# A change to a kernel

A Trainium2 kernel in raw Bass. Each change is traced through the code before it is run; then its result is given, and at the end why.

## The kernel

This version passes the check below. Parts that the changes do not touch are left out, as marked.

~~~python
from contextlib import ExitStack
import concourse.bass as bass
from concourse import mybir
F32 = mybir.dt.float32
F32R = mybir.dt.float32r
BF16 = mybir.dt.bfloat16
I32 = mybir.dt.int32
U32 = mybir.dt.uint32
ALU = mybir.AluOpType
ACT = mybir.ActivationFunctionType
AX = mybir.AxisListType
P = 128
BATCH, SEQ, D = 4, 512, 256
TOK = BATCH * SEQ
NT = TOK // P
TPB = SEQ // P
KD = D // P
EPS = 1e-5
HP = 16
GH = 4
VW = 32
Q_TERMS = (0, 0, 0, 1, 1, 2)
K_TERMS = (0, 1, 2, 0, 1, 0)
ROWS = HP * len(Q_TERMS)
SHIFT = 2
SLOTS = 4
# ... lines 27 to 33 left out
class Link:
    def __init__(self, eng, sem):
        self.eng, self.sem, self.count = eng, sem, 0
# ... lines 37 to 40 left out
def scope(nc, ctx):
    def sb(name, shape, dt=F32):
        return ctx.enter_context(nc.sbuf_tensor(name, shape, dt))
    def ps(name, shape):
        return ctx.enter_context(nc.psum_tensor(name, shape, F32))
    def sem(name):
        return ctx.enter_context(nc.semaphore(name))
    return sb, ps, sem
class Norm:
    def __init__(self, sb, sem, name):
        self.stats, self.mv, self.dev = sb(f"st{name}", [P, NT, 6]), sb(f"mv{name}", [P, NT, 2]), sb(f"dev{name}", [P, NT])
        self.var_ready, self.dev_done, self.done = sem(f"var_ready{name}"), sem(f"dev_done{name}"), sem(f"done{name}")
def norm_stats(dve, link, ln, src, b):
    for t in range(b * TPB, (b + 1) * TPB):
        ins = dve.bn_stats(ln.stats[:, t, :], src[:, t, :])
    link(ins)
    for t in range(b * TPB, (b + 1) * TPB):
        ins = dve.bn_aggr(ln.mv[:, t, :], ln.stats[:, t, :])
# ... lines 59 to 63 left out
def norm_apply(dve, link, ln, src, dst, b):
# ... lines 65 to 67 left out
    for t in range(b * TPB, (b + 1) * TPB):
        dve.tensor_scalar(dst[:, t, :], src[:, t, :], ln.mv[:, t, 0:1], ln.dev[:, t:t + 1],
                          ALU.subtract, ALU.mult).then_inc(ln.done, 1)
def setup(nc, env, ins):
    with ExitStack() as ctx:
        sb, ps, sem = scope(nc, ctx)
# ... lines 74 to 76 left out
        def _(sp):
            sp.dma_start(env.X[:, :, :], ins["x"].rearrange("(t p) d -> p t d", p=P)).then_inc(env.x_loaded, 16)
        @block.gpsimd
        def _(pool):
# ... lines 81 to 90 left out
            pool.affine_select(out=env.sums[:, :], in_=env.sums[:, :], compare_op=ALU.not_equal, fill=1.0,
                               base=-HP, pattern=[[-VW, GH]], channel_multiplier=1)
# ... lines 93 to 106 left out
def project(nc, env, ins, lay, experts=None):
    L, hd, halves, gpb = lay.name, lay.hd, lay.halves, lay.gpb
    heads, width = lay.heads, lay.heads * HP
    with ExitStack() as ctx:
        sb, ps, sem = scope(nc, ctx)
# ... lines 112 to 114 left out
        W = {w: sb(f"w{w}{L}", [P, KD, width]) for w in "qkv"}
        bias = {w: sb(f"b{w}{L}", [P, halves]) for w in "qk"}
        bv = sb(f"bv{L}", [1, width])
        parts = sb(f"parts{L}", [P, 2, 3, SEQ], BF16)
        rest = sb(f"rest{L}", [P, 2, SEQ])
        ln = Norm(sb, sem, f"p{L}")
        YG = sb(f"YG{L}p", [P, GDEEP, D])
        tp = ps(f"tp{L}", [P, 2, SEQ])
        pv = ps(f"pv{L}", [P, 2, SEQ])
        pq = ps(f"pq{L}", [P, 2, SEQ])
        w_zero, w_loaded, ctx_loaded = sem(f"w_zero{L}"), sem(f"w_loaded{L}"), sem(f"ctx_loaded{L}")
        chain, va_ones, added = sem(f"chain{L}"), sem(f"va_ones{L}"), sem(f"added{L}p")
        gathered = [sem(f"gathered{i}p{L}") for i in range(GDEEP if experts else 0)]
        tp_ready, xnt_done = sem(f"tp_ready{L}"), sem(f"xnt_done{L}")
# ... lines 129 to 135 stand in the diff
        @block.sync
        def _(sp):
            sp.dma_start(ctxT[:, :, :], ins["ctxT"].rearrange("(k p) t -> p k t", p=P)).then_inc(ctx_loaded, 16)
            sp.wait_ge(w_zero, 1)
            for w in "qkv":
                src = ins[f"W{w}{L}"].rearrange("(k p) (h d) -> k p h d", p=P, d=hd)
                for k in range(KD):
                    dst = W[w][:, k, :].rearrange("p (h d) -> p h d", d=HP)[:, :, 0:hd]
                    sp.dma_start(dst, src[k]).then_inc(w_loaded, 16)
            for w in "qk":
                src = ins[f"b{w}{L}"]
                if hd == HP:
                    with nc.allow_non_contiguous_dma(reason="a small bias"):
                        sp.dma_start(bias[w][:, :], src.rearrange("(f p) -> p f", p=P)).then_inc(w_loaded, 16)
                else:
                    for h in range(heads):
                        with nc.allow_non_contiguous_dma(reason="a small bias"):
                            sp.dma_start(bias[w][HP * h:HP * h + hd, 0:1],
# ... lines 154 to 166 stand in the diff
            if hd != HP:
                for w in "qkv":
                    pool.memset(W[w][:, :, :], 0.0)
# ... lines 170 to 175 stand in the diff
            else:
                pool.wait_ge(ctx_loaded, 16)
                fill_slots(pool, env)
        @block.vector
        def _(dve):
            link = Link(dve, chain)
            dve.memset(env.VA[:, 0:lay.groups, :, :], 1.0).then_inc(va_ones, 1)
            def split(i):
                w, half, b = units[i]
# ... lines 185 to 187 left out
                dve.scalar_tensor_tensor(rest[:, i % 2, :], pq[:, i % 2, :], bias[w][:, half:half + 1],
                                         parts[:, i % 2, 0, :], ALU.add, ALU.subtract).then_inc(r1_done, 1)
                dve.wait_ge(p2_done, i + 1)
                dve.tensor_tensor(parts[:, i % 2, 2, :], rest[:, i % 2, :], parts[:, i % 2, 1, :],
                                  ALU.subtract).then_inc(p3_done, 1)
            for b in range(BATCH):
                if experts:
                    for n in range(b * TPB * experts.K, (b + 1) * TPB * experts.K):
                        add_gathered(dve, env, experts, YG, gathered, added, n)
                elif b == 0:
                    dve.wait_ge(env.x_loaded, 16)
                for half in range(halves):
                    split(b * halves + half)
                if experts:
                    dve.wait_ge(added, (b + 1) * TPB * experts.K)
# ... lines 203 to 205 left out
            norm_apply(dve, link, ln, env.X, XN, BATCH - 1)
            for i in range(n_k, len(units)):
                split(i)
        @block.scalar
        def _(act):
            act.wait_ge(va_ones, 1)
            for t in range(NT):
                act.wait_ge(v_ready, t + 1)
                b, kt = divmod(t, TPB)
                dst = env.VA[:, b * gpb:(b + 1) * gpb, kt, :].rearrange("p g (h c) -> p g h c", c=VW)
                src = pv[:, t % 2, 0:width].rearrange("p (g h c) -> p g h c", h=GH, c=HP)
                for g in range(gpb):
                    ins_ = act.copy(dst[:, g, :, 0:HP], src[:, g, :, :])
                ins_.then_inc(v_done, 1)
            def split(i):
# ... lines 221 to 227 stand in the diff
                act.copy(parts[:, i % 2, 1, :], rest[:, i % 2, :]).then_inc(p2_done, 1)
            def turned(b):
                for k in range(KD):
                    act.wait_ge(tp_ready, b * KD + k + 1)
                    act.copy(XNT[:, k, b * SEQ:(b + 1) * SEQ], tp[:, k, :]).then_inc(xnt_done, 1)
            for b in range(BATCH):
                for half in range(halves):
                    split(b * halves + half)
                norm_root(act, env, ln, b)
            turned(0)
            for b in range(BATCH):
                if b + 1 < BATCH:
                    turned(b + 1)
                for half in range(halves):
                    split(n_k + b * halves + half)
        @block.tensor
        def _(pe):
# ... lines 245 to 254 left out
            def unit(i):
                w, half, b = units[i]
# ... lines 257 to 259 left out
                for k in range(KD):
                    m = pe.matmul(pq[:, i % 2, :], W[w][:, k, half * P:(half + 1) * P],
                                  src[:, k, b * SEQ:(b + 1) * SEQ], start=(k == 0), stop=(k == KD - 1))
# ... lines 263 to 269 left out
                        m = pe.transpose(tp[:, k, j * P:(j + 1) * P], XN[:, b * TPB + j, k * P:(k + 1) * P],
                                         env.ident[:, :])
                    m.then_inc(tp_ready, 1)
            for i in range(n_k):
                unit(i)
            turn(0)
            for b in range(BATCH):
                if b + 1 < BATCH:
                    turn(b + 1)
# ... lines 279 to 290 stand in the diff
        NM = sb(f"NM{L}", [GH * TPB, 2, SHIFT, P], BF16)
        OSB = sb(f"OSB{L}", [P, 2, SEQ])
        RC, RX = sb(f"RC{L}", [P, 2, TPB, GH]), sb(f"RX{L}", [P, TPB, P])
        S1 = ps(f"S1{L}", [P, 2, SEQ])
# ... lines 295 to 305 stand in the diff
        def steps(eng, step):
            for c in range(SLOTS + 1):
                step(0, c)
            if NG > 2 * SLOTS:
                with eng.Fori(1, NG // SLOTS - 1) as r:
                    for c in range(1, 1 + SLOTS):
                        step(r, c)
            for c in range(1, SLOTS):
                step(NG // SLOTS - 1, c)
        def last(r, c, ahead):
# ... lines 316 to 348 stand in the diff
                pool.tensor_copy(VG[:, c % 2, :, :], env.VA[:, n, :, :]).then_inc(vg_ready, 1)
            steps(pool, step)
        @block.tensor
        def _(pe):
            def maxima(r, c, h, q):
                n, slot = r * SLOTS + c, c % SLOTS
                if h == 0 and q == 0:
                    pe.wait_ge(qk_loaded[slot], loads * (r + c // SLOTS + 1))
                i = n * GH * TPB + h * TPB + q
                wait(pe, max_done, i - 1)
                pe.matmul(S1[:, q % 2, :], QS[0:ROWS, slot, h, q * P:(q + 1) * P], KS[0:ROWS, slot, h, :],
                          start=True, stop=True).then_inc(s1_ready, 1)
            def turn(r, c):
                n = r * SLOTS + c
                pe.wait_ge(max_done, GH * TPB * (n + 1))
                wait(pe, on_done, n - 3)
                pe.transpose(MISC[0:GH * TPB, 0:P], M[:, c % 2, :], env.ident[:, :]).then_inc(mt_ready, 1)
            def scores(r, c, h, u):
                n, slot = r * SLOTS + c, c % SLOTS
                if h == 0 and u == 0:
                    pe.wait_ge(nm_loaded[slot], 16 * SHIFT * (r + c // SLOTS + 1))
                i = n * 2 * GH + h * 2 + u
                wait(pe, exp_done, i - 1)
                for j in range(2):
                    kt = 2 * u + j
                    m = pe.matmul(S2[:, u, j, :], KS[0:ROWS + SHIFT, slot, h, kt * P:(kt + 1) * P],
                                  QS[0:ROWS + SHIFT, slot, h, :], start=True, stop=True)
                m.then_inc(s2_ready, 1)
            def values(r, c, kt):
                n = r * SLOTS + c
                if kt == 0:
                    pe.wait_ge(exp_done, 2 * GH * (n + 1))
                    pe.wait_ge(vg_ready, n + 1)
                    wait(pe, osb_done, n)
                for h in range(GH):
                    m = pe.matmul(PV[VW * h:VW * (h + 1), :], VG[:, c % 2, kt, VW * h:VW * (h + 1)],
                                  PT[:, c % 2, h, kt, :], start=(kt == 0), stop=(kt == TPB - 1))
                if kt == TPB - 1:
                    m.then_inc(pv_ready, 1)
            def columns(r, c, turned):
                n = r * SLOTS + c
                pe.wait_ge(osb_done, n + 1)
                pe.wait_ge(nm_done, turned)
                wait(pe, on_done, n)
                for q in range(TPB):
                    m = pe.matmul(MISC[:, q * GH:(q + 1) * GH], OSB[:, c % 2, q * P:(q + 1) * P], env.sums[:, :],
                                  start=True, stop=True)
                m.then_inc(cols_ready, 1)
            def spread(r, c):
                n = r * SLOTS + c
                pe.wait_ge(rx_done, n + 1)
# ... lines 400 to 406 stand in the diff
                        maxima(0, c, h, q)
            turn(0, 0)
            def step(r, c):
                n = r * SLOTS + c
                least = n if isinstance(r, int) else 2
                for h in range(GH):
                    for u in range(2):
                        if not last(r, c, 2):
                            maxima(r, c + 2, h, 2 * u)
# ... lines 416 to 418 left out
                        if u == 0 and h >= 1 and least >= 1:
                            values(r, c - 1, h - 1)
# ... lines 421 to 424 left out
                if least >= 1:
                    values(r, c - 1, TPB - 1)
# ... lines 427 to 430 left out
            for kt in range(TPB):
                values(r, c, kt)
# ... lines 433 to 436 left out
        def _(act):
            def negate(r, c):
                n = r * SLOTS + c
                act.wait_ge(mt_ready, n + 1)
                if not (isinstance(r, int) and n < 2):
                    act.wait_ge(nm_loaded[(c - 2) % SLOTS], 16 * SHIFT * (r + (c - 2) // SLOTS + 1))
                act.activation(NM[:, c % 2, 0, :], MISC[0:GH * TPB, 0:P], ACT.Copy, scale=-1.0).then_inc(nm1_done, 1)
            def keep(r, c):
                n = r * SLOTS + c
                act.wait_ge(pv_ready, n + 1)
                wait(act, on_done, n - 1)
                act.copy(OSB[:, c % 2, :], PV[:, :]).then_inc(osb_done, 1)
            def widen(r, c):
# ... lines 450 to 452 left out
                act.copy(RX[:, :, :].rearrange("p q (h i) -> p q h i", i=VW),
                         RC[:, c % 2, :, :].unsqueeze(3).to_broadcast([P, TPB, GH, VW])).then_inc(rx_done, 1)
            negate(0, 0)
            def step(r, c):
                n = r * SLOTS + c
                least = n if isinstance(r, int) else 2
                wait(act, pv_ready, n - 1)
                for h in range(GH):
                    for u in range(2):
                        act.wait_ge(s2_ready, n * 2 * GH + h * 2 + u + 1)
                        act.activation(PT[:, c % 2, h, 2 * u:2 * u + 2, :], S2[:, u, :, :], ACT.Exp,
                                       scale=lay.scale).then_inc(exp_done, 1)
# ... lines 465 to 475 left out
        def _(dve):
            def maxima(r, c, h):
                n = r * SLOTS + c
                if h == 0:
                    wait(dve, mt_ready, n - 1)
                for q in range(TPB):
                    i = n * GH * TPB + h * TPB + q
                    dve.wait_ge(s1_ready, i + 1)
                    dve.tensor_reduce(M[:, c % 2, h * TPB + q:h * TPB + q + 1], S1[:, q % 2, :], AX.X,
                                      ALU.max).then_inc(max_done, 1)
            def negate(r, c):
                dve.wait_ge(nm1_done, r * SLOTS + c + 1)
                dve.scalar_tensor_tensor(NM[:, c % 2, 1, :], MISC[0:GH * TPB, 0:P], -1.0, NM[:, c % 2, 0, :],
                                         ALU.mult, ALU.subtract).then_inc(nm_done, 1)
            def invert(r, c):
# ... lines 491 to 493 left out
                dve.reciprocal(RC[:, c % 2, :, :], MISC[:, 0:TPB * GH].rearrange("p (q h) -> p q h", h=GH)).then_inc(rc_done, 1)
            def normalize(r, c):
                n = r * SLOTS + c
                dve.wait_ge(spread_ready, n + 1)
                dve.tensor_tensor(env.ON[:, n, :], OSB[:, c % 2, :], MISC[:, :], ALU.mult).then_inc(on_done, 1)
            for c in range(2):
                for h in range(GH):
                    maxima(0, c, h)
            negate(0, 0)
            def step(r, c):
                least = r * SLOTS + c if isinstance(r, int) else 3
                for h in range(GH):
# ... lines 506 to 518 left out
def pick(dve, link, env, w, E, K, logits, cut):
# ... lines 520 to 525 left out
    link(dve.tensor_tensor(w.lg[:, :, :], w.lg[:, :, :], w.red[:, :].unsqueeze(2).to_broadcast(wide), ALU.subtract))
def softmax_top(dve, link, env, w, E, K, floor):
# ... lines 528 to 532 left out
    link(dve.tensor_tensor(w.pr[:, :, :], w.ex[:, :, :], w.red2[:, :].unsqueeze(2).to_broadcast(wide), ALU.mult))
    for t in range(NT):
        ins = dve.max(w.top[:, t, :], w.pr[:, t, :])
    link(ins)
    for t in range(NT):
        ins = dve.max_index(w.idx[:, t, :], w.top[:, t, :], w.pr[:, t, :])
    link(ins)
    link(dve.tensor_copy(w.idf[:, :, :], w.idx[:, :, 0:K].rearrange("p t k -> p k t")))
    for k in range(K):
        ins = dve.tensor_tensor(w.hot[:, k, :, :], env.iota[:, 0:E].unsqueeze(1).to_broadcast(wide),
                                w.idf[:, k, :].unsqueeze(2).to_broadcast(wide), ALU.is_equal)
# ... lines 544 to 548 left out
    src, dst, d = w.all, w.tmp, 1
    while d < NT:
        if 2 * d >= NT:
            dst = w.run[:, 1:NT + 1, :]
        dve.tensor_copy(dst[:, 0:d, :], src[:, 0:d, :])
        link(dve.tensor_tensor(dst[:, d:NT, :], src[:, d:NT, :], src[:, 0:NT - d, :], ALU.add))
        src, dst, d = dst, w.pr if dst is w.tmp else w.tmp, 2 * d
class Work:
    pass
def routing_buffers(sb, L, E, K):
    w = Work()
    w.lg, w.ex, w.pr, w.all, w.tmp = (sb(f"{n}{L}", [P, NT, E]) for n in ("lg", "ex", "pr", "all", "tmp"))
    w.red, w.red2 = sb(f"red{L}", [P, NT]), sb(f"red2{L}", [P, NT])
    w.top, w.idx = sb(f"top{L}", [P, NT, 8]), sb(f"idx{L}", [P, NT, 8], U32)
    w.idf, w.hot = sb(f"idf{L}", [P, K, NT]), sb(f"hot{L}", [P, K, NT, E])
    w.run = sb(f"run{L}", [P, NT + 1, E])
# ... lines 565 to 591 stand in the diff
        ln1, ln2 = Norm(sb, sem, "r0"), Norm(sb, sem, "f0")
        w = routing_buffers(sb, "0", E0, K0)
        scaled = sem("scaled0r")
# ... lines 595 to 602 stand in the diff
        block = ctx.enter_context(nc.Block())
        @block.sync
        def _(sp):
            sp.dma_start(gamma[:, :], ins["gamma"].partition_broadcast(P)).then_inc(r_loaded, 16)
            sp.dma_start(beta[:, :], ins["beta"].partition_broadcast(P)).then_inc(r_loaded, 16)
            with nc.allow_non_contiguous_dma(reason="a small matrix"):
# ... lines 609 to 619 stand in the diff
                pool.tensor_tensor(Hn[:, t, :], XF[:, t, :], gamma[:, :], ALU.mult).then_inc(scaled, 1)
                pool.wait_ge(scaled, t + 1)
                pool.tensor_tensor(Hn[:, t, :], Hn[:, t, :], beta[:, :], ALU.add).then_inc(xf_done, 1)
            load_weights_low(pool, env.EW, 0, 0)
            pool.wait_ge(env.filled, FILLS)
            pool.wait_ge(xf_done, NT)
            pool.wait_ge(slots_done, 1)
            for t in range(NT):
                for k in range(K0):
                    pool.indirect_dma_start(
                        out=env.xs0[:, :], out_offset=bass.IndirectOffsetOnAxis(ap=into[:, k, t:t + 1], axis=0),
                        in_=Hn[:, t, :], in_offset=None, bounds_check=E0 * CAP0 - 1, oob_is_err=False,
                    ).then_inc(scattered, 16)
# ... lines 633 to 639 stand in the diff
                    for k in range(KD):
                        m = pe.matmul(lgp[:, t, :], XFT[:, k, t * P:(t + 1) * P], Wr[:, k, :],
                                      start=(k == 0), stop=(k == KD - 1))
                return m
            pe.wait_ge(t_loaded, 48)
            for b in range(BATCH):
                pe.wait_ge(ln2.done, (b + 1) * TPB)
                for n in range(b * KD, (b + 1) * KD):
                    if n >= 2:
                        pe.wait_ge(xft_done, n - 1)
# ... lines 650 to 655 left out
            router(BATCH - 1).then_inc(lg_ready, 1)
# ... lines 657 to 660 left out
        def _(act):
            for b in range(BATCH + 1):
                if b < BATCH:
# ... lines 664 to 666 left out
            act.wait_ge(t_loaded, 48)
            for n in range(BATCH * KD):
                t4, k = divmod(n, KD)
                act.wait_ge(tp_ready, n + 1)
                act.activation(XFT[:, k, t4 * SEQ:(t4 + 1) * SEQ], tp[:, n % 2, :], ACT.Identity,
# ... lines 672 to 677 left out
        def _(dve):
            link = Link(dve, chain)
            for b in range(BATCH + 2):
                if b < BATCH:
                    for t in range(b * TPB, (b + 1) * TPB):
                        dve.wait_ge(wo_ready, t + 1)
                        dve.tensor_tensor(env.X[:, t, :], po[:, t % 2, 0:D], env.X[:, t, :], ALU.add).then_inc(x_done, 1)
                    dve.wait_ge(x_done, (b + 1) * TPB)
                    norm_stats(dve, link, ln1, env.X, b)
                if 1 <= b <= BATCH:
# ... lines 688 to 703 left out
            link(dve.scalar_tensor_tensor(w.slot[:, :, :], w.idf[:, :, :], float(CAP0), w.rank[:, :, :],
                                          ALU.mult, ALU.add))
            link(dve.scalar_tensor_tensor(into[:, :, :], w.over[:, :, :], float(FAR), w.slot[:, :, :],
# ... lines 707 to 716 left out
STAGES = 3
class Weights:
    def __init__(self, sb, sem):
        FB = FF0 // P
        self.stage = sb("stage", [P, STAGES, WCH])
        self.w12 = [sb(f"w12{n}", [P, 2, KD, 2 * FF0], F32R) for n in "hl"]
        self.w3 = [sb(f"w3{n}", [P, 2, FB, D], F32R) for n in "hl"]
        self.staged = [sem(f"staged{i}") for i in range(STAGES)]
        self.high_done, self.low_done = sem("w_high_done"), sem("w_low_done")
    def part(self, low, s, c):
# ... lines 727 to 734 left out
def load_weights(sp, ins, ew, e, s):
    n12 = KD * 2 * FF0 // WCH
    for c in range(PIECES):
        if not isinstance(e, int) or piece_at(e, c) >= STAGES:
            sp.wait_ge(ew.low_done, piece_at(e, c) - STAGES + 1)
        if c < n12:
            k, f = divmod(c * WCH, 2 * FF0)
            src = ins["W12T"][e].rearrange("(k p) f -> k p f", p=P)[k, :, f:f + WCH]
            dst = ew.stage[:, c % STAGES, :]
        else:
            j = (c - n12) * WCH // D
            src = ins["W3T"][e].rearrange("(j p) d -> p j d", p=P)[:, j:j + WCH // D, :]
            dst = ew.stage[:, c % STAGES, :].rearrange("p (j d) -> p j d", d=D)
        sp.dma_start(dst, src).then_inc(ew.staged[c % STAGES], 16)
def load_weights_high(act, ew, e, s, pieces=range(PIECES)):
    for c in pieces:
        act.wait_ge(ew.staged[c % STAGES], 16 * (e * (PIECES // STAGES) + c // STAGES + 1))
        act.copy(ew.part(0, s, c), ew.stage[:, c % STAGES, :]).then_inc(ew.high_done, 1)
def load_weights_low(pool, ew, e, s):
    for c in range(PIECES):
        pool.wait_ge(ew.high_done, piece_at(e, c) + 1)
        pool.tensor_tensor(ew.part(1, s, c), ew.stage[:, c % STAGES, :], ew.part(0, s, c).bitcast(F32),
                           ALU.subtract).then_inc(ew.low_done, 1)
PASSES = ((0, 0), (0, 1), (1, 0))
def experts0(nc, env, ins):
# ... lines 760 to 765 left out
    with ExitStack() as ctx:
        sb, ps, sem = scope(nc, ctx)
        rows = env.ON[:, :, :].rearrange("p g t -> p (g t)")
# ... lines 769 to 773 left out
        G, U = ps("Gm0", [P, 2, SEQ]), ps("Um0", [P, 2, SEQ])
        TP, Y = ps("TPm0", [P, 2, SEQ]), ps("Ym0", [P, 2, SEQ])
# ... lines 776 to 791 left out
        def _(sp):
            def load(r, s):
                sp.dma_start(XS[:, s, :, :], env.xs0[:, :].rearrange("(e n p) d -> e p n d", p=P, n=NTE)[2 * r + s]
                             ).then_inc(x_loaded[s], 16)
            for s in range(2):
                load(0, s)
            def expert(r, s):
# ... lines 799 to 801 left out
                if not (isinstance(r, int) and r == E0 // 2 - 1):
                    sp.wait_ge(tp_ready, NTE * (e + 1))
                    load(r + 1, s)
# ... lines 805 to 810 left out
        def _(pool):
# ... lines 812 to 816 left out
        def _(pe):
# ... lines 818 to 856 left out
        def _(act):
# ... lines 858 to 882 left out
        def _(dve):
# ... lines 884 to 915 left out
class Slots:
    def __init__(self, K, rows, slot, weight):
        self.K, self.rows, self.slot, self.weight = K, rows, slot, weight
def gather(pool, ex, YG, gathered, added, n):
# ... lines 920 to 922 left out
    pool.indirect_dma_start(
        out=YG[:, n % GDEEP, :], out_offset=None, in_=ex.rows[:, :],
        in_offset=bass.IndirectOffsetOnAxis(ap=ex.slot[:, k, t:t + 1], axis=0),
# ... lines 926 to 933 left out
def combine(nc, env, ex, out):
    with ExitStack() as ctx:
        sb, ps, sem = scope(nc, ctx)
# ... lines 937 to 941 left out
        def _(pool):
# ... lines 943 to 945 left out
        def _(dve):
            for n in range(NT * ex.K):
                add_gathered(dve, env, ex, YG, gathered, added, n)
        @block.sync
        def _(sp):
            for t in range(0, NT, 2):
                sp.wait_ge(added, ex.K * (t + 2))
                sp.dma_start(out.rearrange("(t p) d -> p t d", p=P)[:, t:t + 2, :], env.X[:, t:t + 2, :]
                             ).then_inc(sent, 16)
            sp.wait_ge(sent, 16 * (NT // 2))
def route1(nc, env, ins, lay):
# ... lines 957 to 963 stand in the diff
        s2b, f2b = sb("s2b", [1, D]), sb("f2b", [E1, D])
        ln1 = Norm(sb, sem, "r1")
        w = routing_buffers(sb, "1", E1, K1)
        comb, combT = sb("comb", [P, NT, E1]), sb("combT", [E1, TOK])
        fill, ntile, base, ends = sb("fill", [P, E1]), sb("ntile", [P, E1]), sb("base", [P, E1]), sb("ends", [P, E1])
        sq, many, upto = sb("sq", [P, E1, E1]), sb("many", [P, E1, NT]), sb("upto", [1, TILES1, E1])
        tile_e = sb("tile_e", [1, TILES1])
# ... lines 971 to 978 stand in the diff
        gs_ready, ge_done, at_done, comb_done, ct_ready, ct_done, ys_ready, shared_done, folded = (
            sem(n + "1r") for n in ("gs_ready", "ge_done", "at_done", "comb_done", "ct_ready", "ct_done", "ys_ready",
                                    "shared_done", "folded"))
        block = ctx.enter_context(nc.Block())
        n_small = 8
        @block.sync
        def _(sp):
            with nc.allow_non_contiguous_dma(reason="small matrices and vectors"):
                sp.dma_start(gate[:, :, :], ins["gateT"].rearrange("(k p) e -> p k e", p=P)).then_inc(r_loaded, 16)
                sp.dma_start(s1b[:, :], ins["s_fc1_b"].rearrange("(j p) -> p j", p=P)).then_inc(r_loaded, 16)
                sp.dma_start(smul[:, :], ins["s_mult"].rearrange("(j p) -> p j", p=P)).then_inc(r_loaded, 16)
# ... lines 990 to 996 stand in the diff
                sp.dma_start(env.W1[:, k, :, :], ins["fc1T"].rearrange("e (k p) f -> k p e f", p=P)[k]).then_inc(env.w1_loaded, 16)
            sp.wait_ge(wo_ready, NT)
            for k in range(FF1 // P):
# ... lines 1000 to 1006 stand in the diff
            pool.wait_ge(slots_done, 1)
            for t in range(NT):
                for k in range(K1):
                    pool.indirect_dma_start(
                        out=env.xs1[:, :], out_offset=bass.IndirectOffsetOnAxis(ap=env.slot1[:, k, t:t + 1], axis=0),
                        in_=XF[:, t, :], in_offset=None).then_inc(scattered, 16)
# ... lines 1013 to 1019 stand in the diff
                    for k in range(KD):
                        m = pe.matmul(lgp[:, t, :], XFT[:, k, t * P:(t + 1) * P], gate[:, k, :],
                                      start=(k == 0), stop=(k == KD - 1))
                return m
            pe.wait_ge(r_loaded, 16 * n_small)
            for b in range(BATCH):
                pe.wait_ge(ln1.done, (b + 1) * TPB)
                for n in range(b * KD, (b + 1) * KD):
                    if n >= 2:
# ... lines 1029 to 1035 left out
            router(BATCH - 1).then_inc(lg_ready, 1)
            def shared_in(c):
                for j in range(JS):
# ... lines 1039 to 1041 left out
                    for half in range(2):
                        for k in range(KD):
                            m = pe.matmul(pg[:, 2 * (i % 2) + half, :], s1[:, k, half * FFS + j * P:half * FFS + (j + 1) * P],
                                          XFT[:, k, c * SEQ:(c + 1) * SEQ], start=(k == 0), stop=(k == KD - 1))
                    m.then_inc(gs_ready, 1)
            def shared_out(c):
                pe.wait_ge(at_done, JS * (c + 1))
                pe.wait_ge(folded, JS)
                for q in range(TPB):
# ... lines 1051 to 1053 left out
                    for j in range(JS):
                        pe.matmul(pw[:, t % 2, 0:D], AT[:, j, q * P:(q + 1) * P], s2[:, j, :],
                                  start=(j == 0), stop=False)
                    pe.matmul(pw[:, t % 2, 0:D], env.ones[0:1, :], s2b[:, :], start=False, stop=False)
                    pe.matmul(pw[:, t % 2, 0:D], combT[:, t * P:(t + 1) * P], f2b[:, :],
# ... lines 1059 to 1064 left out
            for t4 in range(TPB):
# ... lines 1066 to 1069 left out
                for j in range(TPB):
                    m = pe.transpose(pw[0:E1, t4 % 2, j * P:(j + 1) * P], comb[:, t4 * TPB + j, :], env.ident[:, :])
                m.then_inc(ct_ready, 1)
            pe.wait_ge(ct_done, TPB)
            for c in range(BATCH):
                shared_out(c)
                if c + 1 < BATCH:
                    shared_in(c + 1)
        @block.scalar
        def _(act):
            for b in range(BATCH):
                norm_root(act, env, ln1, b)
            for n in range(TPB * KD):
                t4, k = divmod(n, KD)
                act.wait_ge(tp_ready, n + 1)
                act.copy(XFT[:, k, t4 * SEQ:(t4 + 1) * SEQ], pg[:, n % 2, :]).then_inc(xft_done, 1)
            act.wait_ge(lg_sub, 1)
            act.activation(w.ex[:, :, :], w.lg[:, :, :], ACT.Exp).then_inc(ex_done, 1)
            act.wait_ge(r_loaded, 16 * n_small)
# ... lines 1089 to 1101 left out
            for t4 in range(TPB):
                act.wait_ge(ct_ready, t4 + 1)
                act.copy(combT[:, t4 * SEQ:(t4 + 1) * SEQ], pw[0:E1, t4 % 2, :]).then_inc(ct_done, 1)
            for c in range(1, BATCH):
                gelu(c)
        @block.vector
        def _(dve):
            link = Link(dve, chain)
            for b in range(BATCH + 1):
                if b < BATCH:
                    for t in range(b * TPB, (b + 1) * TPB):
                        dve.wait_ge(wo_ready, t + 1)
                        dve.tensor_tensor(env.X[:, t, :], pw[:, t % 2, 0:D], env.X[:, t, :], ALU.add).then_inc(x_done, 1)
                    dve.wait_ge(x_done, (b + 1) * TPB)
# ... lines 1116 to 1136 left out
            link(dve.tensor_tensor(many[:, :, :], fill[:, :].unsqueeze(2).to_broadcast([P, E1, NT]),
                                   w.red[:, :].unsqueeze(1).to_broadcast([P, E1, NT]), ALU.is_gt))
            link(dve.tensor_reduce(ntile[:, :], many[:, :, :], AX.X, ALU.add))
            link(dve.tensor_tensor(sq[:, :, :], ntile[:, :].unsqueeze(1).to_broadcast([P, E1, E1]),
# ... lines 1141 to 1143 left out
            link(dve.tensor_tensor(upto[:, :, :], env.iota[0:1, :].unsqueeze(2).to_broadcast([1, TILES1, E1]),
                                   ends[0:1, :].unsqueeze(1).to_broadcast([1, TILES1, E1]), ALU.is_ge))
            link(dve.tensor_reduce(tile_e[:, :], upto[:, :, :], AX.X, ALU.add))
            link(dve.tensor_scalar(env.expert[:, :], tile_e[:, :], float(E1 - 1), None, ALU.min))
            link(dve.scalar_tensor_tensor(
                w.lg[:, :, :], base[:, :].unsqueeze(1).to_broadcast([P, NT, E1]), float(P), rk[:, 0:NT, :],
                ALU.mult, ALU.add))
            for k in range(K1):
                link(dve.tensor_tensor(w.tmp[:, :, :], w.lg[:, :, :], w.hot[:, k, :, :], ALU.mult))
                link(dve.tensor_reduce(w.slot[:, k, :], w.tmp[:, :, :], AX.X, ALU.add))
            link(dve.tensor_copy(env.slot1[:, :, :], w.slot[:, :, :]))
# ... lines 1155 to 1158 left out
            for k in range(K1):
                link(dve.tensor_tensor(env.wt1[:, k, :], w.top[:, :, k], w.red2[:, :], ALU.mult))
                wide = env.wt1[:, k, :].unsqueeze(2).to_broadcast([P, NT, E1])
# ... lines 1162 to 1167 left out
            for c in range(BATCH):
                if c:
                    shared(c)
                for q in range(TPB):
                    t = c * TPB + q
                    dve.wait_ge(ys_ready, t + 1)
                    dve.tensor_tensor(env.X[:, t, :], pw[:, t % 2, 0:D], env.X[:, t, :], ALU.add).then_inc(shared_done, 1)
def experts1(nc, env, ins):
    KF = FF1 // P
    with ExitStack() as ctx:
        sb, ps, sem = scope(nc, ctx)
# ... lines 1179 to 1184 left out
        TP, H = ps("TP1", [P, 2, SEQ]), ps("H1", [P, 2, SEQ])
        TA, Y = ps("TA1", [P, 2, SEQ]), ps("Y1", [P, 2, SEQ])
# ... lines 1187 to 1206 left out
        def _(sp):
# ... lines 1208 to 1215 left out
        def _(pool):
# ... lines 1217 to 1224 left out
        def _(pe):
# ... lines 1226 to 1275 left out
        def _(act):
# ... lines 1277 to 1300 left out
        def _(dve):
# ... lines 1302 to 1328 left out
def recycle(nc):
    used = sorted(s if isinstance(s, int) else s.num for s in nc.released_uncleared_semaphores)
    with nc.Block() as block:
        @block.gpsimd
        def _(pool):
# ... lines 1334 to 1338 left out
class Layer:
    def __init__(self, name, heads, hd, scale):
        self.name, self.heads, self.hd, self.scale = name, heads, hd, scale
        self.gpb = heads // GH
        self.groups = BATCH * self.gpb
        self.halves = heads * HP // P
def program(nc, ins, out):
    lay0 = Layer("0", 8, 4, (D / 8) ** -0.5)
    lay1 = Layer("1", 16, 16, 16 ** -0.5)
    env = Work()
    with ExitStack() as ctx:
        sb, ps, sem = scope(nc, ctx)
        env.X = sb("X", [P, NT, D])
        env.ident, env.ones, env.before = (sb(n, [P, P]) for n in ("ident", "ones", "before"))
        env.sums = sb("sums", [P, GH])
        env.earlier, env.iota = sb("earlier", [P, E1, E1]), sb("iota", [P, TILES1])
# ... lines 1355 to 1360 stand in the diff
        def dram(name, shape, dt=F32):
            return nc.dram_tensor(name, shape, dt, kind="Internal").ap()
        env.xs0, env.ys0 = dram("xs0", [E0 * CAP0, D]), dram("ys0", [E0 * CAP0, D])
# ... lines 1364 to 1374 stand in the diff
                    setup(nc, env, ins)
                project(nc, env, ins, lay, experts)
# ... lines 1377 to 1390 stand in the diff
                "p (k e d) -> p k e d", k=FF1 // P, e=E1)
            route1(nc, env, ins, lay1)
            experts1(nc, env, ins)
            combine(nc, env, ex1, out)
def kernel(**a):
    import numpy as np
    import concourse.bacc as bacc
    from concourse.bass_utils import run_bass_kernel_spmd
    a = {k: np.asarray(v) for k, v in a.items()}
# ... lines 1400 to 1415 left out
    ins, feeds = {}, {}
# ... lines 1417 to 1419 left out
        ins[name] = nc.dram_tensor(f"in_{name}", v.shape, mybir.dt.from_np(v.dtype), kind="ExternalInput").ap()
# ... lines 1421 to 1423 left out
    return np.asarray(r.results[0]["out"]).reshape(BATCH, SEQ, D)
~~~

## The check

Each version is built for the chip and then run in the instruction-level simulator with its race detector on. The run must end, and the outputs must be finite and agree with the reference within bounds. A version can fail by a data race, a semaphore race, a deadlock, NaN or inf, wrong values, a read of memory that it has not written, or a refusal by the build. The simulator fills memory that was never written with NaN and refuses most reads of bytes that still belong to an earlier tile. The race detector takes semaphore waits and drains, with what follows from them, as order. Queue order serves between TensorE's matmuls and transposes, except in the row-tile case below; on another engine it does not order a compute instruction's write after an earlier compute instruction's read, whatever the distance. It also counts as data races, when nothing orders them, two engines on one PSUM bank and 32-partition quadrant, reads included; two matmuls from different row tiles of one tiling mode into one bank and quadrant; and two Pool instructions in which different Q7 cores both read or both write the same 16 partitions, the cores being counted from each operand's start partition. A wait on an engine's compute instruction covers its earlier compute instructions. Most reads of SBUF or PSUM bytes last written under another tensor's name are refused, padding included.

## Change 1, to the kernel above

~~~diff
--- before.py
+++ after.py
@@ -129,7 +129,7 @@
         v_ready, v_done = sem(f"v_ready{L}"), sem(f"v_done{L}")
         qk_ready, p1_done, r1_done, p2_done, p3_done = (
             sem(f"{n}{L}") for n in ("qk_ready", "p1_done", "r1_done", "p2_done", "p3_done"))
-        stored = [sem(f"stored{i}{L}") for i in range(2)]
+        st = env.stacks
         block = ctx.enter_context(nc.Block())
         units = [(w, half, b) for w in "kq" for b in range(BATCH) for half in range(halves)]
         n_k = halves * BATCH
@@ -154,13 +154,17 @@
                                          src[hd * h:hd * h + hd].unsqueeze(1)).then_inc(w_loaded, 16)
             sp.dma_start(bv[0:1, :].rearrange("o (h d) -> o h d", d=HP)[:, :, 0:hd],
                          ins[f"bv{L}"].rearrange("(o h d) -> o h d", o=1, d=hd)).then_inc(w_loaded, 16)
+            load_out_weights(sp, env, ins, lay)
             for i, (w, half, b) in enumerate(units):
                 sp.wait_ge(p3_done, i + 1)
                 first = b * gpb + half * (P // (GH * HP))
                 dst = env.scr[w][:, first:first + 2, :, :].rearrange("s g r t -> (g r) s t")
-                sp.dma_start(dst, parts[:, i % 2, :, :]).then_inc(stored[i % 2], 16)
-            for i in range(2):
-                sp.wait_ge(stored[i], 16 * len(units) // 2)
+                sp.dma_start(dst, parts[:, i % 2, :, :]).then_inc(st.stored[i % 2], 16)
+                if i == n_k + 2:
+                    for j in range(2):
+                        sp.wait_ge(st.stored[j], 16 * (n_k // 2 + 1))
+                    for n in range(SLOTS - 1):
+                        load_stacks(sp, env, 0, n)
         weights = 16 * (3 * KD + 1 + (2 if hd == HP else 2 * heads))
         @block.gpsimd
         def _(pool):
@@ -170,6 +174,10 @@
                 for w in "qk":
                     pool.memset(bias[w][:, :], 0.0)
             pool.memset(bv[:, :], 0.0).then_inc(w_zero, 1)
+            pool.memset(env.WO[:, :, :], 0.0).then_inc(env.wo_zero, 1)
+            pool.wait_ge(env.wo_zero, 1)
+            pool.memset(st.KS[ROWS:ROWS + 32, :, :, :], 1.0).then_inc(st.shift_ones, 1)
+            pool.wait_ge(st.shift_ones, 1)
             if experts:
                 for n in range(NT * experts.K):
                     gather(pool, experts, YG, gathered, added, n)
@@ -221,7 +229,7 @@
                 w, half, b = units[i]
                 act.wait_ge(qk_ready, i + 1)
                 if i >= 2:
-                    act.wait_ge(stored[i % 2], 16 * (i // 2))
+                    act.wait_ge(st.stored[i % 2], 16 * (i // 2))
                 act.activation(parts[:, i % 2, 0, :], pq[:, i % 2, :], ACT.Identity,
                                bias=bias[w][:, half:half + 1]).then_inc(p1_done, 1)
                 act.wait_ge(r1_done, i + 1)
@@ -279,12 +287,24 @@
                 pe.wait_ge(xnt_done, KD * (b + 1))
                 for half in range(halves):
                     unit(n_k + b * halves + half)
+class Stacks:
+    def __init__(self, sb, sem, L):
+        self.QS, self.KS = (sb(f"{n}{L}", [P, SLOTS, GH, SEQ], BF16) for n in ("QS", "KS"))
+        self.stored = [sem(f"stored{i}{L}") for i in range(2)]
+        self.qk_loaded = [sem(f"qk_loaded{i}{L}") for i in range(SLOTS)]
+        self.shift_ones = sem(f"shift_ones{L}")
+def load_stacks(sp, env, r, c):
+    n, slot, st = r * SLOTS + c, c % SLOTS, env.stacks
+    for stack, terms, w in ((st.QS, Q_TERMS, "q"), (st.KS, K_TERMS, "k")):
+        for i, part in enumerate(terms):
+            sp.dma_start(stack[HP * i:HP * (i + 1), slot, :, :],
+                         env.scr[w][part, n, :, :].rearrange("(h d) t -> d h t", d=HP)).then_inc(st.qk_loaded[slot], 16)
 def attend(nc, env, lay):
     L, NG = lay.name, lay.groups
     with ExitStack() as ctx:
         sb, ps, sem = scope(nc, ctx)
-        QS = sb(f"QS{L}", [P, SLOTS, GH, SEQ], BF16)
-        KS = sb(f"KS{L}", [P, SLOTS, GH, SEQ], BF16)
+        st = env.stacks
+        QS, KS, qk_loaded = st.QS, st.KS, st.qk_loaded
         PT = sb(f"PT{L}", [P, 2, GH, TPB, SEQ])
         VG = sb(f"VG{L}", [P, 2, TPB, P])
         M = sb(f"M{L}", [P, 2, GH * TPB])
@@ -295,11 +315,10 @@
         S2 = ps(f"S2{L}", [P, 2, 2, SEQ])
         PV = ps(f"PV{L}", [P, SEQ])
         MISC = ps(f"MISC{L}", [P, SEQ])
-        qk_loaded = [sem(f"qk_loaded{i}{L}") for i in range(SLOTS)]
         nm_loaded = [sem(f"nm_loaded{i}{L}") for i in range(SLOTS)]
-        (shift_ones, s1_ready, max_done, mt_ready, nm1_done, nm_done, s2_ready, exp_done, vg_ready, pv_ready,
+        (s1_ready, max_done, mt_ready, nm1_done, nm_done, s2_ready, exp_done, vg_ready, pv_ready,
          osb_done, cols_ready, rc_done, rx_done, spread_ready, on_done) = (sem(n + L) for n in (
-             "shift_ones", "s1_ready", "max_done", "mt_ready", "nm1_done", "nm_done", "s2_ready", "exp_done",
+             "s1_ready", "max_done", "mt_ready", "nm1_done", "nm_done", "s2_ready", "exp_done",
              "vg_ready", "pv_ready", "osb_done", "cols_ready", "rc_done", "rx_done", "spread_ready", "on_done"))
         loads = 16 * (len(Q_TERMS) + len(K_TERMS))
         block = ctx.enter_context(nc.Block())
@@ -316,33 +335,24 @@
             return isinstance(r, int) and SLOTS * r + c + ahead >= NG
         @block.sync
         def _(sp):
-            def load(r, c):
-                n, slot = r * SLOTS + c, c % SLOTS
-                for stack, terms, w in ((QS, Q_TERMS, "q"), (KS, K_TERMS, "k")):
-                    for i, part in enumerate(terms):
-                        sp.dma_start(stack[HP * i:HP * (i + 1), slot, :, :],
-                                     env.scr[w][part, n, :, :].rearrange("(h d) t -> d h t", d=HP)
-                                     ).then_inc(qk_loaded[slot], 16)
             def shift(r, c):
                 n, slot = r * SLOTS + c, c % SLOTS
                 sp.wait_ge(nm_done, n + 1)
                 for i in range(SHIFT):
                     sp.dma_start(QS[ROWS + i:ROWS + i + 1, slot, :, :].rearrange("o h (q t) -> o (h q) t", t=P),
                                  NM[:, c % 2, i, :]).then_inc(nm_loaded[slot], 16)
-            for c in range(SLOTS - 1):
-                load(0, c)
             shift(0, 0)
+            for j in range(2):
+                sp.wait_ge(st.stored[j], 16 * BATCH * lay.halves)
             def step(r, c):
                 if not last(r, c, 3):
                     wait(sp, s2_ready, 8 * (r * SLOTS + c))
-                    load(r, c + 3)
+                    load_stacks(sp, env, r, c + 3)
                 if not last(r, c, 1):
                     shift(r, c + 1)
             steps(sp, step)
         @block.gpsimd
         def _(pool):
-            pool.memset(KS[ROWS:ROWS + 32, :, :, :], 1.0).then_inc(shift_ones, 1)
-            pool.wait_ge(shift_ones, 1)
             def step(r, c):
                 n = r * SLOTS + c
                 wait(pool, pv_ready, n - 1)
@@ -400,7 +410,7 @@
                 for q in range(TPB):
                     m = pe.transpose(MISC[:, q * P:(q + 1) * P], RX[:, q, :], env.ident[:, :])
                 m.then_inc(spread_ready, 1)
-            pe.wait_ge(shift_ones, 1)
+            pe.wait_ge(st.shift_ones, 1)
             for c in range(2):
                 for h in range(GH):
                     for q in range(TPB):
@@ -565,27 +575,27 @@
     w.rank, w.over = sb(f"rank{L}", [P, K, NT]), sb(f"over{L}", [P, K, NT])
     w.slot = sb(f"pos{L}", [P, K, NT])
     return w
-def out_projection(pe, env, lay, WO, po, wo_loaded, wo_ready, x_done):
-    pe.wait_ge(wo_loaded, 16 * (lay.gpb * GH + 1))
+def out_projection(pe, env, lay, po, wo_ready, x_done):
+    pe.wait_ge(env.wo_loaded, 16 * (lay.gpb * GH + 1))
     for t in range(NT):
         b, q = divmod(t, TPB)
         if t >= 2:
             pe.wait_ge(x_done, t - 1)
         for g in range(lay.gpb):
-            m = pe.matmul(po[:, t % 2, 0:D], env.ON[:, b * lay.gpb + g, q * P:(q + 1) * P], WO[:, g, :],
+            m = pe.matmul(po[:, t % 2, 0:D], env.ON[:, b * lay.gpb + g, q * P:(q + 1) * P], env.WO[:, g, :],
                           start=(g == 0), stop=(g == lay.gpb - 1))
         m.then_inc(wo_ready, 1)
-def load_out_weights(sp, ins, lay, WO, wo_zero, wo_loaded):
-    sp.wait_ge(wo_zero, 1)
+def load_out_weights(sp, env, ins, lay):
+    sp.wait_ge(env.wo_zero, 1)
     for g in range(lay.gpb):
         for h in range(GH):
             r = (g * GH + h) * lay.hd
-            sp.dma_start(WO[VW * h:VW * h + lay.hd, g, :], ins[f"Wo{lay.name}"][r:r + lay.hd, :]).then_inc(wo_loaded, 16)
-    sp.dma_start(WO[HP:HP + 1, 0, :], ins[f"bo{lay.name}"].unsqueeze(0)).then_inc(wo_loaded, 16)
+            sp.dma_start(env.WO[VW * h:VW * h + lay.hd, g, :], ins[f"Wo{lay.name}"][r:r + lay.hd, :]
+                         ).then_inc(env.wo_loaded, 16)
+    sp.dma_start(env.WO[HP:HP + 1, 0, :], ins[f"bo{lay.name}"].unsqueeze(0)).then_inc(env.wo_loaded, 16)
 def route0(nc, env, ins, lay):
     with ExitStack() as ctx:
         sb, ps, sem = scope(nc, ctx)
-        WO = sb("WO0", [P, lay.gpb, D])
         Hn, XF, XFT = sb("H0", [P, NT, D]), sb("XF0", [P, NT, D]), sb("XFT0", [P, KD, TOK])
         gamma, beta, Wr = sb("gamma", [P, D]), sb("beta", [P, D]), sb("Wr", [P, KD, E0])
         gammaT, betaT = sb("gammaT", [P, KD]), sb("betaT", [P, KD])
@@ -595,8 +605,8 @@
         into = sb("into0", [P, K0, NT], U32)
         po, tp = ps("po0", [P, 2, SEQ]), ps("tp0r", [P, 2, SEQ])
         lgp, rk = ps("lgp0", [P, NT, E0]), ps("rk0", [P, NT, E0])
-        wo_zero, wo_loaded, wo_ready, x_done, chain, xf_done, r_loaded, t_loaded = (sem(n + "0r") for n in (
-            "wo_zero", "wo_loaded", "wo_ready", "x_done", "chain", "xf_done", "r_loaded", "t_loaded"))
+        wo_ready, x_done, chain, xf_done, r_loaded, t_loaded = (sem(n + "0r") for n in (
+            "wo_ready", "x_done", "chain", "xf_done", "r_loaded", "t_loaded"))
         tp_ready, xft_done, lg_ready, lg_sub, ex_done, run_done, rk_ready, slots_done, scattered = (
             sem(n + "0r") for n in ("tp_ready", "xft_done", "lg_ready", "lg_sub", "ex_done", "run_done", "rk_ready",
                                     "slots_done", "scattered"))
@@ -609,11 +619,9 @@
                 sp.dma_start(Wr[:, :, :], ins["WrT"].rearrange("(k p) e -> p k e", p=P)).then_inc(t_loaded, 16)
                 sp.dma_start(gammaT[:, :], ins["gamma"].rearrange("(k p) -> p k", p=P)).then_inc(t_loaded, 16)
                 sp.dma_start(betaT[:, :], ins["beta"].rearrange("(k p) -> p k", p=P)).then_inc(t_loaded, 16)
-            load_out_weights(sp, ins, lay, WO, wo_zero, wo_loaded)
             load_weights(sp, ins, env.EW, 0, 0)
         @block.gpsimd
         def _(pool):
-            pool.memset(WO[:, :, :], 0.0).then_inc(wo_zero, 1)
             pool.wait_ge(r_loaded, 32)
             for t in range(NT):
                 pool.wait_ge(ln2.done, t + 1)
@@ -633,7 +641,7 @@
             pool.wait_ge(scattered, 16 * NT * K0)
         @block.tensor
         def _(pe):
-            out_projection(pe, env, lay, WO, po, wo_loaded, wo_ready, x_done)
+            out_projection(pe, env, lay, po, wo_ready, x_done)
             def router(b):
                 pe.wait_ge(xft_done, (b + 1) * KD)
                 for t in range(b * TPB, (b + 1) * TPB):
@@ -957,7 +965,6 @@
     JS = FFS // P
     with ExitStack() as ctx:
         sb, ps, sem = scope(nc, ctx)
-        WO = sb("WO1", [P, lay.gpb, D])
         XF, XFT = sb("XF1", [P, NT, D]), sb("XFT1", [P, KD, TOK])
         gate, s1, s2 = sb("gate", [P, KD, E1]), sb("s1", [P, KD, 2 * FFS]), sb("s2", [P, JS, D])
         s1b, smul = sb("s1b", [P, 2 * JS]), sb("smul", [P, JS])
@@ -971,8 +978,8 @@
         GE, AT = sb("GE1", [P, 2, SEQ]), sb("AT1", [P, JS, SEQ])
         pw, pg = ps("pw1", [P, 2, SEQ]), ps("pg1", [P, 4, SEQ])
         lgp, rk = ps("lgp1", [P, NT, E1]), ps("rk1", [P, NT + 1, E1])
-        wo_zero, wo_loaded, wo_ready, x_done, chain, xf_done, r_loaded, chain_p = (sem(n + "1r") for n in (
-            "wo_zero", "wo_loaded", "wo_ready", "x_done", "chain", "xf_done", "r_loaded", "chain_p"))
+        wo_ready, x_done, chain, xf_done, r_loaded, chain_p = (sem(n + "1r") for n in (
+            "wo_ready", "x_done", "chain", "xf_done", "r_loaded", "chain_p"))
         tp_ready, xft_done, lg_ready, lg_sub, ex_done, run_done, rk_ready, slots_done, scattered = (
             sem(n + "1r") for n in ("tp_ready", "xft_done", "lg_ready", "lg_sub", "ex_done", "run_done", "rk_ready",
                                     "slots_done", "scattered"))
@@ -990,7 +997,6 @@
                 sp.dma_start(env.mult[:, :, :], ins["mult"].rearrange("e (k p) -> p e k", p=P)).then_inc(r_loaded, 16)
             sp.dma_start(s2b[:, :], ins["s_fc2_b"].unsqueeze(0)).then_inc(r_loaded, 16)
             sp.dma_start(f2b[:, :], ins["fc2_b"]).then_inc(r_loaded, 16)
-            load_out_weights(sp, ins, lay, WO, wo_zero, wo_loaded)
             sp.dma_start(s1[:, :, :], ins["s_fc1T"].rearrange("(k p) f -> p k f", p=P)).then_inc(r_loaded, 16)
             sp.dma_start(s2[:, :, :], ins["s_fc2T"].rearrange("(j p) d -> p j d", p=P)).then_inc(r_loaded, 16)
             for k in range(KD):
@@ -1000,7 +1006,6 @@
                 sp.dma_start(env.W2[:, k, :, :], ins["fc2T"].rearrange("e (k p) d -> k p e d", p=P)[k]).then_inc(env.w2_loaded, 16)
         @block.gpsimd
         def _(pool):
-            pool.memset(WO[:, :, :], 0.0).then_inc(wo_zero, 1)
             pool.wait_ge(r_loaded, 16 * n_small)
             for j in range(JS):
                 pool.tensor_scalar(s2[:, j, :], s2[:, j, :], smul[:, j:j + 1], None, ALU.mult).then_inc(folded, 1)
@@ -1013,7 +1018,7 @@
             pool.wait_ge(scattered, 16 * NT * K1)
         @block.tensor
         def _(pe):
-            out_projection(pe, env, lay, WO, pw, wo_loaded, wo_ready, x_done)
+            out_projection(pe, env, lay, pw, wo_ready, x_done)
             def router(b):
                 pe.wait_ge(xft_done, (b + 1) * KD)
                 for t in range(b * TPB, (b + 1) * TPB):
@@ -1355,6 +1360,7 @@
         env.slot0, env.wt0 = sb("slot0", [P, K0, NT], U32), sb("wt0", [P, K0, NT])
         env.slot1, env.wt1 = sb("slot1", [P, K1, NT], U32), sb("wt1", [P, K1, NT])
         env.eps = sb("eps", [P, 1])
+        env.WO = sb("WO", [P, max(lay0.gpb, lay1.gpb), D])
         env.x_loaded, env.filled = sem("x_loaded"), sem("filled")
         env.expert = sb("expert", [1, TILES1], I32)
         env.mult = sb("mult", [P, E1, FF1 // P])
@@ -1364,11 +1370,13 @@
         env.xs1, env.ys1 = dram("xs1", [TILES1 * P, D]), dram("ys1", [TILES1 * P, D])
         ex0 = Slots(K0, env.ys0, env.slot0, env.wt0)
         ex1 = Slots(K1, env.ys1, env.slot1, env.wt1)
-        def attention(sb, lay, experts=None):
+        def attention(sb, sem, lay, experts=None):
             env.scr = {w: dram(f"scr{w}{lay.name}", [3, lay.groups, GH * HP, SEQ], BF16) for w in "qk"}
             env.ON = sb(f"ON{lay.name}", [P, lay.groups, SEQ])
+            env.wo_zero, env.wo_loaded = sem(f"wo_zero{lay.name}"), sem(f"wo_loaded{lay.name}")
             with ExitStack() as values:
-                vsb, _, _ = scope(nc, values)
+                vsb, _, vsem = scope(nc, values)
+                env.stacks = Stacks(vsb, vsem, lay.name)
                 env.VA = vsb(f"VA{lay.name}", [P, lay.groups, TPB, GH * VW])
                 if lay is lay0:
                     env.zeros = vsb("zeros", [P, ZROWS * D // P])
@@ -1377,14 +1385,14 @@
                 attend(nc, env, lay)
         with ExitStack() as first:
             sb, _, sem = scope(nc, first)
-            attention(sb, lay0)
+            attention(sb, sem, lay0)
             env.EW = Weights(sb, sem)
             route0(nc, env, ins, lay0)
             experts0(nc, env, ins)
         recycle(nc)
         with ExitStack() as second:
             sb, _, sem = scope(nc, second)
-            attention(sb, lay1, ex0)
+            attention(sb, sem, lay1, ex0)
             env.W1 = sb("W1", [P, KD, E1, 2 * FF1])
             env.w1_loaded, env.w2_loaded = sem("w1_loaded"), sem("w2_loaded")
             env.W2 = env.ON[:, :, :].rearrange("p g t -> p (g t)")[:, 0:FF1 // P * E1 * D].rearrange(
~~~

### Trace

1. Hunks in order.
- 129: local `stored` goes; `st = env.stacks`.
- 154: SP in `project` calls `load_out_weights`, counts stores on `st.stored`, drops the final store waits, and at `i == n_k + 2` waits and loads stacks 0..2.
- 170: Pool memsets `env.WO` (`wo_zero`) and `st.KS[96:128]` (`shift_ones`).
- 221: ACT waits on `st.stored`.
- 279, 295, 316: `Stacks` holds `QS`, `KS`, `stored`, `qk_loaded`, `shift_ones`; `attend` loses its first loads and memset; its SP waits on `st.stored` after `shift(0, 0)`.
- 400: PE waits on `st.shift_ones`.
- 565 to 1013: `WO`, `wo_zero`, `wo_loaded` leave both routes for `env`.
- 1355 to 1377: `env.WO` is global; `wo_*` semaphores are per layer; `Stacks` lives in the `values` scope.

2. Numbers. Layer 0: heads 8, `gpb` 2, `halves` 8·16/128 = 1, `n_k` 4, 8 units, 8 groups. Layer 1: heads 16, `gpb` 4, `halves` 2, `n_k` 8, 16 units, 16 groups. `first = b * gpb + half * 2`; each unit writes groups `first`, `first + 1`.

3. Are the groups of the early loads stored? `load_stacks(sp, env, 0, n)` for n = 0, 1, 2 reads `scr["q"]` and `scr["k"]` groups 0..2.
- Layer 0: k units are 0..3. Q unit 4 (b 0) writes groups 0, 1; unit 5 (b 1) writes 2, 3. The wait is 16·(2 + 1) = 48 on each semaphore. `stored[0]` counts units 0, 2, 4, 6; `stored[1]` counts 1, 3, 5. So 48 means units 0, 2, 4 and 1, 3, 5.
- Layer 1: q unit 8 writes groups 0, 1; unit 9 (half 1) writes 2, 3. The wait is 16·5 = 80: units 0..8 even and 1..9 odd.
By count, every group read is covered.

4. Can another increment meet that wait? The wait is issued at i = n_k + 2, after unit 6's store on `stored[0]` is already in flight in layer 0. The Trainium skill, DMA: Bandwidth & Descriptors, warns that with two DMAs in flight on one semaphore the later one's early completions can fill the count. Are units 4 and 6 in flight together? Unit 6's store follows `sp.wait_ge(p3_done, 7)`. `p3_done` 7 follows `dve.wait_ge(p2_done, 7)`, which follows ACT's `split(6)`, which has `act.wait_ge(st.stored[0], 16 * 3)` ahead of its activation. So `stored[0]` had reached 48 before unit 6's store was issued, and only units 0, 2, 4 could have made it. The value passes 48 once, in a fixed order; unit 6 only raises it from 48 to 64. On `stored[1]`, unit 7 is not issued yet, so 48 is the total so far. Layer 1 is alike: `split(10)` waits for 80 on `stored[0]`. The same ACT line orders the increments for every pair i − 2, i.

5. Do the early loads collide with later stores? Loads read q groups 0..2; units 6, 7 write groups 4..7 (layer 1: units 10..15 write 4..15). The group index is an outer dimension of `scr`, so the byte ranges within each part are disjoint. The loads write `QS`/`KS` partitions 0..95; the Pool memset writes `KS` partitions 96..127. No overlap.

6. `qk_loaded` counts. Slots 0..2 get 12 DMAs each, 192 = `loads`, in `project`. `maxima(0, 0..2)` waits `loads * 1`. In `attend`, `step(0, 0)` loads group 3 into slot 3; `step(0, 1)` loads group 4 into slot 0 behind `s2_ready` 8, and PE waits `loads * (0 + 1 + 1)`. The semaphores are entered in `values`, which spans both blocks, so the totals equal those of the passing version.

7. The removed final waits. `project` used to end with all stores landed. Now units 6, 7 may be in flight at the block's end. `attend` waits `16 * BATCH * lay.halves`: layer 0 gives 64, four units per semaphore; layer 1 gives 128, eight each. Both are the full totals and stand before `steps`, so loads of group 3 onward are ordered after every store.

8. The source of those stores. They read `parts`, allocated in `project`'s `ExitStack` and released when it returns. `attend` then allocates `PT`, `VG`, `M`, `NM`, `OSB` in the freed space. Can an `attend` write reach `parts` bytes while a store still reads them? In `project`, `parts` comes after the tensors of lines 112 to 114 (`ctxT`, `XN`, `XNT`, 16 KiB each by their use), `W`, `bias` and `bv`. With a stack allocator that puts it near 51 to 57 KiB in layer 0 (`W` 3 KiB) and 55 to 61 KiB in layer 1 (`W` 6 KiB, `bv` 1 KiB). In `attend`, `PT` comes first: 2·4·4·512·4 = 64 KiB, buffer 0 at 0..32 KiB, buffer 1 at 32..64 KiB. `parts` then lies under `PT[:, 1]`. Lines 112 to 114 are left out, so these offsets are estimates.

9. Is the write of `PT[:, 1]` ordered after the stores? It is `act.activation(PT[:, c % 2, ...])` for group 1, after `s2_ready` 9. `scores(0, 1, 0, 0)` waits `nm_loaded[1]` 32, which comes from `shift(0, 1)`. SP issues that inside `step(0, 0)`, after both `st.stored` waits. That chain closes it. The writes not behind the chain are `PT[:, 0]`, `VG`, `M`, `NM`: the first lies below 32 KiB, the others from 64 KiB up, over `YG` or later tensors rather than `parts`.

10. `env.WO`. Pool zeroes all four groups under the name `WO`; `sp.wait_ge(env.wo_zero, 1)` precedes the loads; `out_projection` waits 16·(gpb·4 + 1), 144 or 272, the number of DMAs. Within the loads, rows `32h..32h+hd` and row 16 are disjoint for `hd` 4 and 16. Layer 1's memset overwrites what `route0`'s matmuls read; block ends and `recycle` lie between, and those matmuls were also waited for through `wo_ready`. The `wo_*` semaphores sit in `first`/`second` and outlive `attend`.

11. Pool neighbours. `memset(bv)` (partition 0), `memset(WO)`, then `memset(KS[96:128])`. The last, counted from its start partition, uses cores 0, 1 on partitions 96..127, which `WO`'s memset and the `W` memsets wrote with cores 6, 7. `pool.wait_ge(env.wo_zero, 1)` separates them and covers earlier Pool instructions; `pool.wait_ge(st.shift_ones, 1)` separates it from what follows. `bv` and `WO` both use core 0 on partition 0.

12. Deadlock? SP blocks only on `wo_zero`, which Pool raises without waiting, and on stores it has issued itself.

13. Space. `attend` held `QS` and `KS` before; it gains `WO`, 4 KiB. `project` gains 32 KiB. Layer 1: `X` 16, `WO` 4, `ON` 32, stacks 32, `VA` 32, three 16 KiB tensors, `W` and `bv` 7, `parts` 6, `rest` 4, about 181 KiB plus `YG` and small tensors, against about 208. `attend` in layer 1: 116 + `PT` 64 + `VG` 4 + `NM` 1 + `OSB` 4 + `RX` 2, about 191 before small tensors. `experts0` and `experts1` gain 4 KiB; their tensors are left out, so no total can be formed.

14. Weighing. No fault is certain. The riskiest new access is the last q stores reading `parts` across the block end; the `sp.wait_ge(st.stored[j], 16 * BATCH * lay.halves)` lines order the overlapping `PT[:, 1]` writes after them, provided the offsets of step 8 hold. Next come space in the expert phases and the shared wait of step 4, which ACT's wait closes. The version is expected to pass.

Verdict before the run: it passes the check (chance of passing: 62 in 100).

### Result

The version passed the check.

## Why change 1 passed

A near version failed with a data race:

~~~text
RaceCondition: Serialization hazard (Pool instruction with Q7 core 6 writing SBUF partitions 96-111 then Pool instruction with Q7 core 0 writing SBUF partitions 96-111): the earlier instruction is Pool instruction #24 and engine Pool is only synchronized with Pool instructions through #17 when the current instruction issues; two Q7 cores both reading, or both writing, the same 16 SBUF partitions at the same time can corrupt data and hang the Pool engine (seen on trn2 hardware). Make the Pool engine wait for the earlier instruction's completion before it issues the current one.
Earlier instruction:
[cut]
~~~

From that version to this one:

~~~diff
--- before.py
+++ after.py
@@ -176,4 +176,5 @@
             pool.memset(bv[:, :], 0.0).then_inc(w_zero, 1)
             pool.memset(env.WO[:, :, :], 0.0).then_inc(env.wo_zero, 1)
+            pool.wait_ge(env.wo_zero, 1)
             pool.memset(st.KS[ROWS:ROWS + 32, :, :, :], 1.0).then_inc(st.shift_ones, 1)
             pool.wait_ge(st.shift_ones, 1)
~~~

The tightest place is Pool's queue in `project`. `pool.memset(env.WO[:, :, :], 0.0)` starts at partition 0, so core 6 writes partitions 96-111. `pool.memset(st.KS[ROWS:ROWS + 32, :, :, :], 1.0)` starts at `ROWS` = 96, so core 0 writes the same 16 partitions. The rule comes from the message: two Q7 cores must not both write the same 16 partitions at once, even in different tensors. The Trainium skill's GPSIMD Engine Reference adds that consecutive Pool instructions are no barrier between cores.

`pool.wait_ge(env.wo_zero, 1)` holds the `KS` memset until the `WO` memset, and with it Pool's earlier memsets, has completed. The near version lacks only that line, and its message names core 6, then core 0, on partitions 96-111. The later instruction is the `KS` memset, the only Pool instruction between the added wait and `pool.wait_ge(st.shift_ones, 1)`. The earlier one, #24, is cut from the message; it is likely the `WO` memset or a full-height `W` or `bias` memset before it. Before the change, the `KS` memset opened Pool's part of `attend`, with no such memset ahead of it in that block.

The other risk, stores left in flight, is closed by `sp.wait_ge(st.stored[j], 16 * BATCH * lay.halves)`, the full totals 64 and 128, ahead of the later `load_stacks` calls; a version without it was not run. The simulator pass settles nothing about the chip.

The trace in hindsight. Step 11 decided it: it counted the cores from partition 96 and named `pool.wait_ge(env.wo_zero, 1)`. Step 14 ranked the `parts` stores as riskiest and omitted this hazard.

Step 12 is false in "SP blocks only on `wo_zero`" and its own stores: in `project` SP also waits on `w_zero` and `p3_done`, in `attend` on `nm_done` and `s2_ready`.

Steps 8 and 9 rested on left-out tensors and a guessed stack allocator; step 13 rested on left-out sizes. The result settles that the build found space and that the detector reported no race on `parts`; it does not confirm the estimated offsets. Step 13 miscounts in "`project` gains 32 KiB": `env.WO` is now live there too, so the gain is 36 KiB, which its own sum of 181 KiB includes. Step 9 is off in "over `YG` or later tensors": by step 8's offsets, `rest` lies at 61 to 65 KiB in layer 1, so `VG` would begin over `rest`.

To carry over. When a change moves a Pool instruction whose operand starts at a partition other than 0 next to other Pool instructions, count the cores from each operand's start partition. Where different cores write the same 16 partitions, check for a wait that covers the earlier instruction, or an explicit drain, between them.
